# The residual sum ahead of the last layer norm in the FFN stage of a fused post-norm decoder layer

A Trainium2 kernel in raw Bass, reviewed for correctness before it was run.

## The reference

~~~python
import numpy as np
import jax
import jax.numpy as jnp
def _softmax(x, axis=-1):
    return jax.nn.softmax(x, axis=axis)
def _gelu(x):
    return jax.nn.gelu(x, approximate=True)
def _silu(x):
    return jax.nn.silu(x)
def _sigmoid(x):
    return jax.nn.sigmoid(x)
def _layernorm(x, axis=-1, eps=1e-05):
    m = jnp.mean(x, axis=axis, keepdims=True)
    v = jnp.var(x, axis=axis, keepdims=True)
    return (x - m) / jnp.sqrt(v + eps)
def _scatter_add(tgt, idx, src, axis=0):
    return tgt.at[idx].add(src)
def _segment_sum(src, seg, n):
    return jax.ops.segment_sum(src, seg, n)
kernel_name = 'mk_decoder_postln_d1_seqx_r8_95b9ea'
def setup_inputs(seed: int=0):
    np.random.seed(seed)
    _w = jnp.asarray
    def _rec_inputs():
        import jax
        import jax.numpy as jnp
        _rk = jax.random.key(seed)
        x = -0.0003929 + 0.9999 * jax.random.normal(jax.random.fold_in(_rk, 1), (16, 56, 256), jnp.float32)
        _lenS = 56 - jax.random.randint(jax.random.fold_in(_rk, 7), (16,), 0, max(1, 56 // 4) + 1, jnp.int32)
        _lenS2 = 1500 - jax.random.randint(jax.random.fold_in(_rk, 8), (16,), 0, max(1, 1500 // 4) + 1, jnp.int32)
        _ctx_2048P = jax.random.normal(jax.random.fold_in(_rk, 11), (16, 16, 256), jnp.float32)
        _ctx_2048c = jax.random.dirichlet(jax.random.fold_in(_rk, 511), 0.3 * jnp.ones((16,), jnp.float32), (16, 1500))
        _ctx_2048t = jnp.einsum('bsk,bkd->bsd', _ctx_2048c, _ctx_2048P)
        _ctx_2048t = _ctx_2048t * jax.lax.rsqrt(jnp.mean(jnp.square(_ctx_2048t)) + 1e-12) * 0.953939
        ctx_2048 = -0.000514642 + 1.00011 * (_ctx_2048t + 0.3 * jax.random.normal(jax.random.fold_in(_rk, 611), (16, 1500, 256), jnp.float32))
        _validS = jnp.arange(56)[None, :] < _lenS[:, None]
        _validS2 = jnp.arange(1500)[None, :] < _lenS2[:, None]
        _causal = jnp.tril(jnp.ones((56, 56), dtype=bool))
        mask_BxS2_ik0 = jnp.where(jnp.broadcast_to(_validS2[:, :], (16, 1500)), 0, 1).astype(jnp.int32)
        return (x, ctx_2048, mask_BxS2_ik0)
    x, ctx_2048, mask_BxS2_ik0 = _rec_inputs()
    def _L0_attn_setup():
        import jax, jax.numpy as jnp
        import numpy as np
        import math
        HIDDEN = 256
        NUM_HEADS = 16
        NUM_KV_HEADS = 8
        HEAD_DIM = HIDDEN // NUM_HEADS
        ROPE_THETA = 1000000.0
        SPARSITY_RATIO = 0.5
        VISION_SPARSITY_RATIO = 0.4
        BATCH = 2
        SEQ = 256
        def rotate_half(x):
            h = x.shape[-1] // 2
            return jnp.concatenate([-x[..., h:], x[..., :h]], axis=-1)
        key = jax.random.key(seed)
        ks = jax.random.split(key, 12)
        s = 1.0 / math.sqrt(HIDDEN)
        return {'hidden_states': jax.random.normal(ks[0], (BATCH, SEQ, HIDDEN), jnp.float32), 'Wq': jax.random.normal(ks[1], (HIDDEN, NUM_HEADS * HEAD_DIM), jnp.float32) * s, 'bq': jax.random.normal(ks[2], (NUM_HEADS * HEAD_DIM,), jnp.float32) * 0.01, 'Wk': jax.random.normal(ks[3], (HIDDEN, NUM_KV_HEADS * HEAD_DIM), jnp.float32) * s, 'bk': jax.random.normal(ks[4], (NUM_KV_HEADS * HEAD_DIM,), jnp.float32) * 0.01, 'Wv': jax.random.normal(ks[5], (HIDDEN, NUM_KV_HEADS * HEAD_DIM), jnp.float32) * s, 'bv': jax.random.normal(ks[6], (NUM_KV_HEADS * HEAD_DIM,), jnp.float32) * 0.01, 'Wo': jax.random.normal(ks[7], (NUM_HEADS * HEAD_DIM, HIDDEN), jnp.float32) * s, 'bo': jax.random.normal(ks[8], (HIDDEN,), jnp.float32) * 0.01, 'Wr': jax.random.normal(ks[9], (HIDDEN, NUM_HEADS), jnp.float32) * s, 'br': jax.random.normal(ks[10], (NUM_HEADS,), jnp.float32) * 0.01}
    _L0_attn_all = _L0_attn_setup()
    _L0_attn_in = {k: v for k, v in _L0_attn_all.items() if k in ('Wq', 'bq', 'Wk', 'bk', 'Wv', 'bv', 'Wo', 'bo', 'Wr', 'br')}
    del _L0_attn_all
    def _L0_xattn_setup():
        import jax, jax.numpy as jnp
        import numpy as np
        import math
        H = 256
        NH = 16
        HD = H // NH
        EPS_LN = 1e-05
        RES_SCALE_MAX = 0.3
        def _nan_clean(x, lim=10000.0):
            return jnp.nan_to_num(x, nan=0.0, posinf=lim, neginf=-lim)
        key = jax.random.key(seed)
        ks = jax.random.split(key, 12)
        B, S, T = (4, 256, 32)
        std = 1.0 / math.sqrt(H)
        return {'hidden_states': jax.random.normal(ks[0], (B, S, H), jnp.float32), 'audio_tokens': jax.random.normal(ks[1], (B, T, H), jnp.float32), 'attention_mask': jax.random.randint(ks[2], (B, T), 0, 2, jnp.int32), 'Wq': jax.random.normal(ks[3], (H, H), jnp.float32) * std, 'bq': jnp.zeros((H,), jnp.float32), 'Wk': jax.random.normal(ks[4], (H, H), jnp.float32) * std, 'bk': jnp.zeros((H,), jnp.float32), 'Wv': jax.random.normal(ks[5], (H, H), jnp.float32) * std, 'bv': jnp.zeros((H,), jnp.float32), 'Wo': jax.random.normal(ks[6], (H, H), jnp.float32) * std, 'bo': jnp.zeros((H,), jnp.float32), 'ln_gamma': jnp.ones((H,), jnp.float32), 'ln_beta': jnp.zeros((H,), jnp.float32), 'residual_scale': jnp.float32(0.05)}
    _L0_xattn_all = _L0_xattn_setup()
    _L0_xattn_in = {k: v for k, v in _L0_xattn_all.items() if k in ('Wq', 'bq', 'Wk', 'bk', 'Wv', 'bv', 'Wo', 'bo', 'ln_gamma', 'ln_beta', 'residual_scale')}
    del _L0_xattn_all
    def _L0_ffn_setup():
        import jax, jax.numpy as jnp
        import numpy as np
        EPS_NORM = 1e-06
        EPS_Q = 1e-08
        QB = 127.0
        def _ternary_quantize(w):
            scale = jnp.maximum(jnp.mean(jnp.abs(w)), EPS_Q)
            w_q = jnp.clip(jnp.round(w / scale), -1.0, 1.0)
            return (w_q, scale)
        def _activation_quant(x):
            gamma = jnp.maximum(jnp.max(jnp.abs(x), axis=-1, keepdims=True), EPS_Q)
            x_q = jnp.clip(jnp.round(x * QB / gamma), -QB, QB)
            return (x_q, gamma / QB)
        def _rmsnorm(x, weight):
            out = x * jax.lax.rsqrt(jnp.mean(x * x, axis=-1, keepdims=True) + EPS_NORM)
            return out * weight
        key = jax.random.key(seed)
        dim, expansion = (256, 4)
        hidden = dim * expansion
        B, S = (4, 512)
        k1, k2, k3 = jax.random.split(key, 3)
        x = jax.random.normal(k1, (B, S, dim), dtype=jnp.float32)
        weight_up = jax.random.normal(k2, (hidden, dim), dtype=jnp.float32) * 0.02
        weight_down = jax.random.normal(k3, (dim, hidden), dtype=jnp.float32) * 0.02
        norm_weight = jnp.ones((dim,), dtype=jnp.float32)
        gamma = jnp.full((dim,), 1e-05, dtype=jnp.float32)
        return {'x': x, 'weight_up': weight_up, 'weight_down': weight_down, 'norm_weight': norm_weight, 'gamma': gamma}
    _L0_ffn_all = _L0_ffn_setup()
    _L0_ffn_in = {k: v for k, v in _L0_ffn_all.items() if k in ('weight_up', 'weight_down', 'norm_weight', 'gamma')}
    del _L0_ffn_all
    return {'x': x, 'ctx_2048': ctx_2048, 'mask_BxS2_ik0': mask_BxS2_ik0, 'L0_attn_Wq': _L0_attn_in['Wq'], 'L0_attn_bq': _L0_attn_in['bq'], 'L0_attn_Wk': _L0_attn_in['Wk'], 'L0_attn_bk': _L0_attn_in['bk'], 'L0_attn_Wv': _L0_attn_in['Wv'], 'L0_attn_bv': _L0_attn_in['bv'], 'L0_attn_Wo': _L0_attn_in['Wo'], 'L0_attn_bo': _L0_attn_in['bo'], 'L0_attn_Wr': _L0_attn_in['Wr'], 'L0_attn_br': _L0_attn_in['br'], 'L0_xattn_Wq': _L0_xattn_in['Wq'], 'L0_xattn_bq': _L0_xattn_in['bq'], 'L0_xattn_Wk': _L0_xattn_in['Wk'], 'L0_xattn_bk': _L0_xattn_in['bk'], 'L0_xattn_Wv': _L0_xattn_in['Wv'], 'L0_xattn_bv': _L0_xattn_in['bv'], 'L0_xattn_Wo': _L0_xattn_in['Wo'], 'L0_xattn_bo': _L0_xattn_in['bo'], 'L0_xattn_ln_gamma': _L0_xattn_in['ln_gamma'], 'L0_xattn_ln_beta': _L0_xattn_in['ln_beta'], 'L0_xattn_residual_scale': _L0_xattn_in['residual_scale'], 'L0_ffn_weight_up': _L0_ffn_in['weight_up'], 'L0_ffn_weight_down': _L0_ffn_in['weight_down'], 'L0_ffn_norm_weight': _L0_ffn_in['norm_weight'], 'L0_ffn_gamma': _L0_ffn_in['gamma']}
def reference(x, ctx_2048, mask_BxS2_ik0, L0_attn_Wq, L0_attn_bq, L0_attn_Wk, L0_attn_bk, L0_attn_Wv, L0_attn_bv, L0_attn_Wo, L0_attn_bo, L0_attn_Wr, L0_attn_br, L0_xattn_Wq, L0_xattn_bq, L0_xattn_Wk, L0_xattn_bk, L0_xattn_Wv, L0_xattn_bv, L0_xattn_Wo, L0_xattn_bo, L0_xattn_ln_gamma, L0_xattn_ln_beta, L0_xattn_residual_scale, L0_ffn_weight_up, L0_ffn_weight_down, L0_ffn_norm_weight, L0_ffn_gamma):
    import jax
    import jax.numpy as jnp
    def _L0_attn_ref(hidden_states, Wq, bq, Wk, bk, Wv, bv, Wo, bo, Wr, br):
        import jax, jax.numpy as jnp
        import numpy as np
        import math
        HIDDEN = 256
        NUM_HEADS = 16
        NUM_KV_HEADS = 8
        HEAD_DIM = HIDDEN // NUM_HEADS
        ROPE_THETA = 1000000.0
        SPARSITY_RATIO = 0.5
        VISION_SPARSITY_RATIO = 0.4
        BATCH = 2
        SEQ = 256
        def rotate_half(x):
            h = x.shape[-1] // 2
            return jnp.concatenate([-x[..., h:], x[..., :h]], axis=-1)
        bsz, q_len, _ = hidden_states.shape
        q = (hidden_states @ Wq + bq).reshape(bsz, q_len, NUM_HEADS, HEAD_DIM).transpose(0, 2, 1, 3)
        k = (hidden_states @ Wk + bk).reshape(bsz, q_len, NUM_KV_HEADS, HEAD_DIM).transpose(0, 2, 1, 3)
        v = (hidden_states @ Wv + bv).reshape(bsz, q_len, NUM_KV_HEADS, HEAD_DIM).transpose(0, 2, 1, 3)
        pos = jnp.arange(q_len, dtype=jnp.float32)
        inv_freq = 1.0 / ROPE_THETA ** (jnp.arange(0, HEAD_DIM, 2, dtype=jnp.float32) / HEAD_DIM)
        freqs = pos[:, None] * inv_freq[None, :]
        emb = jnp.concatenate([freqs, freqs], axis=-1)
        cos = jnp.cos(emb)[None, None, :, :]
        sin = jnp.sin(emb)[None, None, :, :]
        q = q * cos + rotate_half(q) * sin
        k = k * cos + rotate_half(k) * sin
        n_rep = NUM_HEADS // NUM_KV_HEADS
        k = jnp.repeat(k, n_rep, axis=1)
        v = jnp.repeat(v, n_rep, axis=1)
        routing = jax.nn.sigmoid(hidden_states @ Wr + br).transpose(0, 2, 1)
        ratio = VISION_SPARSITY_RATIO if q_len > 64 else SPARSITY_RATIO
        topk = max(1, min(int(q_len * ratio), q_len))
        _, idx = jax.lax.top_k(routing, topk)
        mask = jax.vmap(jax.vmap(lambda i: jnp.zeros((q_len,), bool).at[i].set(True)))(idx)
        scores = jnp.einsum('bhqd,bhkd->bhqk', q, k) / math.sqrt(HEAD_DIM)
        sparse = jnp.where(mask[:, :, None, :], scores, -jnp.inf)
        probs = jax.nn.softmax(sparse.astype(jnp.float32), axis=-1).astype(q.dtype)
        out = jnp.einsum('bhqk,bhkd->bhqd', probs, v)
        out = out.transpose(0, 2, 1, 3).reshape(bsz, q_len, NUM_HEADS * HEAD_DIM)
        return out @ Wo + bo
    def _L0_xattn_ref(hidden_states, audio_tokens, attention_mask, Wq, bq, Wk, bk, Wv, bv, Wo, bo, ln_gamma, ln_beta, residual_scale):
        import jax, jax.numpy as jnp
        import numpy as np
        import math
        H = 256
        NH = 16
        HD = H // NH
        EPS_LN = 1e-05
        RES_SCALE_MAX = 0.3
        def _nan_clean(x, lim=10000.0):
            return jnp.nan_to_num(x, nan=0.0, posinf=lim, neginf=-lim)
        B, S, _ = hidden_states.shape
        T = audio_tokens.shape[1]
        hs = _nan_clean(hidden_states).astype(jnp.float32)
        at = _nan_clean(audio_tokens).astype(jnp.float32)
        def proj(x, W, b, L):
            y = x @ W.T + b
            return y.reshape(B, L, NH, HD).transpose(0, 2, 1, 3)
        q = _nan_clean(proj(hs, Wq, bq, S))
        k = _nan_clean(proj(at, Wk, bk, T))
        v = _nan_clean(proj(at, Wv, bv, T))
        scale = max(math.sqrt(HD), 1e-08)
        scores = jnp.einsum('bhsd,bhtd->bhst', q, k) / scale
        scores = jnp.clip(scores, -50.0, 50.0)
        scores = jnp.nan_to_num(scores, nan=0.0, posinf=50.0, neginf=-50.0)
        attend = (attention_mask.astype(jnp.float32) > 0.5)[:, None, None, :]
        scores = jnp.where(attend, scores, -10000.0)
        scores = jnp.clip(scores, -50.0, 50.0)
        probs = jax.nn.softmax(scores, axis=-1)
        probs = jnp.nan_to_num(probs, nan=0.0, posinf=1.0, neginf=0.0)
        probs = probs / (probs.sum(axis=-1, keepdims=True) + 1e-08)
        ctx = jnp.einsum('bhst,bhtd->bhsd', probs, v)
        ctx = ctx.transpose(0, 2, 1, 3).reshape(B, S, H)
        delta = _nan_clean(ctx @ Wo.T + bo)
        rs = jnp.clip(residual_scale, 0.0, RES_SCALE_MAX)
        delta = rs * delta
        mu = delta.mean(axis=-1, keepdims=True)
        var = jnp.mean((delta - mu) ** 2, axis=-1, keepdims=True)
        delta = (delta - mu) / jnp.sqrt(var + EPS_LN) * ln_gamma + ln_beta
        return delta
    def _L0_ffn_ref(x, weight_up, weight_down, norm_weight, gamma):
        import jax, jax.numpy as jnp
        import numpy as np
        EPS_NORM = 1e-06
        EPS_Q = 1e-08
        QB = 127.0
        def _ternary_quantize(w):
            scale = jnp.maximum(jnp.mean(jnp.abs(w)), EPS_Q)
            w_q = jnp.clip(jnp.round(w / scale), -1.0, 1.0)
            return (w_q, scale)
        def _activation_quant(x):
            gamma = jnp.maximum(jnp.max(jnp.abs(x), axis=-1, keepdims=True), EPS_Q)
            x_q = jnp.clip(jnp.round(x * QB / gamma), -QB, QB)
            return (x_q, gamma / QB)
        def _rmsnorm(x, weight):
            out = x * jax.lax.rsqrt(jnp.mean(x * x, axis=-1, keepdims=True) + EPS_NORM)
            return out * weight
        residual = x
        xn = _rmsnorm(x, norm_weight)
        w_up_q, s_up = _ternary_quantize(weight_up)
        w_down_q, s_down = _ternary_quantize(weight_down)
        x_q, s_x = _activation_quant(xn)
        h = jnp.einsum('bsd,hd->bsh', x_q * s_x, w_up_q * s_up)
        h = jax.nn.silu(h)
        out = jnp.einsum('bsh,dh->bsd', h, w_down_q * s_down)
        return residual + out * gamma
    x = _layernorm(x + _L0_attn_ref(x, L0_attn_Wq, L0_attn_bq, L0_attn_Wk, L0_attn_bk, L0_attn_Wv, L0_attn_bv, L0_attn_Wo, L0_attn_bo, L0_attn_Wr, L0_attn_br), axis=-1)
    x = _layernorm(x + _L0_xattn_ref(x, ctx_2048, mask_BxS2_ik0, L0_xattn_Wq, L0_xattn_bq, L0_xattn_Wk, L0_xattn_bk, L0_xattn_Wv, L0_xattn_bv, L0_xattn_Wo, L0_xattn_bo, L0_xattn_ln_gamma, L0_xattn_ln_beta, L0_xattn_residual_scale), axis=-1)
    x = _layernorm(x + _L0_ffn_ref(x, L0_ffn_weight_up, L0_ffn_weight_down, L0_ffn_norm_weight, L0_ffn_gamma), axis=-1)
    return x
_drawn_inputs = setup_inputs
def setup_inputs(seed=0):
    import zlib
    import numpy as np
    out = dict(_drawn_inputs(seed))
    spreads = {'L0_xattn_bq': (0.0, 0.268),
     'L0_xattn_bk': (0.0, 2.0),
     'L0_xattn_bv': (0.0, 0.1),
     'L0_xattn_bo': (0.0, 0.1),
     'L0_xattn_ln_gamma': (1.0, 0.2),
     'L0_xattn_ln_beta': (0.0, 0.1),
     'L0_ffn_norm_weight': (1.0, 0.6),
     'L0_ffn_gamma': (9.999999747378752e-06, 0.6)}
    factors = {'L0_attn_bq': 30.515,
     'L0_attn_bk': 63.346,
     'L0_attn_bv': 7.412,
     'L0_attn_bo': 8.0,
     'L0_ffn_weight_up': 200.0,
     'L0_ffn_weight_down': 200.0}
    for name, (base, spread) in spreads.items():
        noise = np.random.default_rng([zlib.crc32(name.encode()), seed]).standard_normal(out[name].shape)
        drawn = base * np.exp(spread * noise) if base else spread * noise
        out[name] = jnp.asarray(drawn.astype(out[name].dtype))
    for name, factor in factors.items():
        out[name] = (out[name] * factor).astype(out[name].dtype)
    return out
~~~

## The kernel before

This version gave wrong values:

~~~text
output 0 (16, 56, 256): relative error 2.651e-02 (under 2e-2 is asked for); farthest at (11, 1, 205): 0.8070912957191467 for 1.133176326751709
~~~

Parts that the change does not touch are left out, as marked.

~~~python
from contextlib import ExitStack
import numpy as np
import concourse.bass as bass
from concourse import mybir
F32 = mybir.dt.float32
F32R = mybir.dt.float32r
BF16 = mybir.dt.bfloat16
I32 = mybir.dt.int32
ALU = mybir.AluOpType
ACT = mybir.ActivationFunctionType
AX = mybir.AxisListType
B, SEQ, D = 16, 56, 256
CTX = 1500
NH, HD = 16, 16
NKV = 8
HID = 1024
TOPK = SEQ // 2
TILES = B // 2
SLOT = 64
KD = D // 128
CT = 125
NT = CTX // CT
NCH = 3
CH = CTX // NCH
TPC = NT // NCH
QUAD = 4 * SEQ
HQ = 2 * QUAD
SCALE = float(HD) ** -0.5
CLIP = 50.0
EXP_MAX = float(np.exp(np.float64(CLIP)))
EXP_MIN = float(np.exp(np.float64(-CLIP)))
NEG = -1e30
MAGIC = 1.5 * 2.0 ** 23
QB = 127.0
R_BQK, R_BO1, R_BO2, R_LNG, R_LNB, R_NW, R_FG = 0, 384, 640, 896, 1152, 1408, 1664
R_ALL = 1920
C_BV1, C_BQ2, C_BK2, C_BV2, C_BR, C_RS = 0, 2, 6, 8, 10, 11
C_ALL = 12
K_ID, K_D8, K_D4, K_DJ, K_DH, K_COS, K_SIN = 0, 128, 136, 140, 142, 158, 174
K_ALL = 190
# ... lines 41 to 45 left out
def build(nc, x, xT, ctxT, mask, w_qk, w_v, w_r, w_o, w_q2, w_k2, w_v2, w_o2, w_up, w_down,
          rows, cols, consts, out):
    with ExitStack() as ctx:
        def sb(name, shape, dt=F32):
            return ctx.enter_context(nc.sbuf_tensor(name, shape, dt))
        def sem(name):
            return ctx.enter_context(nc.semaphore(name))
        SC = ctx.enter_context(nc.psum_tensor("SC", [128, 2, 2, 512], F32))
        ACC = ctx.enter_context(nc.psum_tensor("ACC", [128, 2, 512], F32))
        W0 = ctx.enter_context(nc.psum_tensor("W0", [128, 512], F32))
        W1 = ctx.enter_context(nc.psum_tensor("W1", [128, 512], F32))
        W = [W0, W1]
# ... lines 58 to 136 left out
        dl = cut(D)
        xb3 = cut(D)
        x2 = cut(D)
        xn = cut(D)
        xq = cut(D // 2).bitcast(BF16)
# ... lines 142 to 581 left out
        def _(ge):
# ... lines 583 to 586 left out
            with ge.Fori(0, TILES) as t:
                ge.wait_ge(negm_ready, t + 1)
                ge.tensor_tensor(drop[:, :, :], spread(negm[:, :], 1, NH), spread(dh[0:64, :], 2, SEQ),
                                 ALU.mult).then_inc(drop_ready, 1)
                ge.wait_ge(y1_veps, t + 1)
                ge.tensor_tensor(rstd, veps, half[:, :], ALU.pow).then_inc(y1_rstd, 1)
# ... lines 593 to 596 left out
            def attend(n, par, prep0=True, prep1=True):
                for i in range(NT):
# ... lines 599 to 604 left out
                    if i >= 1:
# ... lines 606 to 608 left out
                        first = p2[0] if i == 1 else psum2
                        ge.tensor_tensor(psum2, first, p2[i % 3], ALU.add)\
                          .then_inc(p2_added, 1)
            for c in range(NCH):
# ... lines 613 to 625 left out
        def _(ve):
            ve.wait_ge(const_in, 64)
            ve.tensor_copy(ident_b[:, :], ident)
            ve.memset(mark[:, :], 0.0)
            ve.tensor_scalar(nbr[:, :], cc[:, C_BR:C_BR + 1], -1.0, None, ALU.mult).then_inc(set_cols, 1)
            ve.tensor_scalar(rs[:, :], cc[:, C_RS:C_RS + 1], 0.0, 0.3, ALU.max, ALU.min).then_inc(set_cols, 1)
            ve.tensor_scalar(mbias[:, :], mski, 0.5, None, ALU.is_gt).then_inc(set_mask, 1)
            ve.wait_ge(set_mask, 1)
            ve.tensor_scalar(mscale[:, :], mbias[:, :], SCALE, None, ALU.mult)
            ve.tensor_scalar(mbias[:, :], mbias[:, :], CLIP, -CLIP, ALU.mult, ALU.add).then_inc(set_mask, 1)
            for hi, lo, r, arrived in ((wk_hi, wk_lo, wk_raw, wk_in), (wv_hi, wv_lo, wv_raw, wv_in)):
                ve.wait_ge(arrived, 16)
# ... lines 638 to 641 left out
            for i, (r, arrived) in enumerate(((up_raw, wup_in), (down_raw, wdn_in))):
                ve.wait_ge(arrived, 16)
                ve.tensor_reduce(wsum[:, i:i + 1], r, AX.X, ALU.add, apply_absolute_value=True)\
                  .then_inc(wq_abs, 1)
            ve.wait_ge(wq_sum, 1)
            ve.tensor_scalar(wscale[:, :], W0[:, 0:2], 1.0 / (D * HID), 1e-8, ALU.mult, ALU.max)\
              .then_inc(wq_mean, 1)
            ve.wait_ge(wq_mean, 1)
            ve.reciprocal(winv[:, :], wscale[:, :]).then_inc(wq_inv, 1)
            ve.tensor_scalar(sgam[:, :], rc[:, R_FG:R_FG + D], wscale[:, 1:2], None, ALU.mult)
            ve.wait_ge(wq_inv, 1)
            for i, (r, o) in enumerate(((up_raw, wup), (down_raw, wdn))):
                ve.tensor_scalar(r, r, winv[:, i:i + 1], MAGIC, ALU.mult, ALU.add).then_inc(wq_scaled, 1)
                ve.wait_ge(wq_scaled, i + 1)
                ve.tensor_scalar(r, r, -MAGIC, 1.0, ALU.add, ALU.min).then_inc(wq_round, 1)
                ve.wait_ge(wq_round, i + 1)
                ve.tensor_scalar(o[:, :, :].rearrange("p k n -> p (k n)"), r, -1.0, None, ALU.max)\
                  .then_inc(wq_done, 1)
            def wait_apart(semaphore, value):
                ve.wait_ge(semaphore, value)
                ve.tensor_copy(mark[:, 1:2], mark[:, 0:1])
            def stage1(t):
                ve.wait_ge(qk_ready, t + 1)
                ve.tensor_tensor(qk, W0[:, 0:384], rc[:, R_BQK:R_BQK + 384], ALU.add).then_inc(qk_biased, 1)
                ve.wait_ge(qk_biased, t + 1)
                heads = "p (h d) -> p h d"
                q3, c3, r3 = (a.rearrange(heads, d=HD) for a in (qk, rcos, qkr))
                cos = kc[:, K_COS:K_COS + HD]
                ve.tensor_tensor(c3, q3, spread(cos, 1, 24), ALU.mult).then_inc(rope_cos, 1)
                for h in range(2):
                    o, i = (slice(0, 8), slice(8, 16))[::1 - 2 * h]
                    ve.tensor_tensor(r3[:, :, o], q3[:, :, i],
                                     spread(kc[:, K_SIN + o.start:K_SIN + o.stop], 1, 24), ALU.mult)\
                      .then_inc(rope_sin, 1)
                ve.wait_ge(rope_cos, t + 1)
                ve.wait_ge(rope_sin, t * 2 + 2)
                ve.tensor_tensor(qkr, qkr, rcos, ALU.add).then_inc(roped, 1)
                ve.wait_ge(er_ready, t + 1)
                for b in range(2):
                    ve.tensor_tensor(
                        vbd[:, b, :, :].rearrange("p g (j d) -> p g j d", j=2),
                        spread(W1[:, 128 + 128 * b:256 + 128 * b].rearrange(
                            "p (g d) -> p g d", d=HD), 2, 2),
                        spread(spread(dj, 2, HD), 1, NKV), ALU.mult).then_inc(vbd_ready, 1)
                ve.tensor_scalar(er[0:64, :], er[0:64, :], 1.0, None, ALU.add).then_inc(sig_plus, 1)
                ve.wait_ge(sig_plus, t + 1)
                ve.reciprocal(sg[0][0:64, 0:SEQ], er[0:64, 0:SEQ]).then_inc(sig_ready, 1)
                wait_apart(sig_ready, t + 1)
                cur = 0
                for r in range(4):
                    nxt = 1 + r % 2
                    ve.max(m8[0:64, :], sg[cur][0:64, :]).then_inc(top8, 1)
                    wait_apart(top8, t * 4 + (r + 1))
                    ve.match_replace(sg[nxt][0:64, :], m8[0:64, :], sg[cur][0:64, :], -1.0)\
                      .then_inc(top8_out, 1)
                    wait_apart(top8_out, t * 4 + (r + 1))
                    cur = nxt
                ve.tensor_scalar(negm[:, :], sg[cur][0:64, 0:SEQ], 0.0, NEG, ALU.is_ge, ALU.mult)\
                  .then_inc(negm_ready, 1)
                ve.wait_ge(x_in, t * 16 + 16)
                ve.tensor_tensor(xb, xt, rc[:, R_BO1:R_BO1 + D], ALU.add).then_inc(xb_ready, 1)
                ve.wait_ge(kT_ready, t + 1)
                for b in range(2):
                    ve.tensor_tensor(kbd[:, b, :].rearrange("p (g k) -> p g k", g=NKV),
                                     spread(W1[:, SLOT * b:SLOT * b + SEQ], 1, NKV),
                                     spread(d8, 2, SEQ), ALU.mult).then_inc(kbd_ready, 1)
                for j in range(2):
                    ve.wait_ge(s1_ready, t * 2 + (j + 1))
                    s3 = W[j][:, 0:NKV * SEQ].rearrange("p (g k) -> p g k", g=NKV)
                    ve.tensor_reduce(st_max[:, 8 * j:8 * j + 8], s3, AX.X, ALU.max).then_inc(s1_max, 1)
                    ve.wait_ge(s1_max, t * 2 + (j + 1))
                    ve.tensor_tensor(pe4[:, :, j, :], s3, spread(st_max[:, 8 * j:8 * j + 8], 2, SEQ),
                                     ALU.subtract).then_inc(s1_sub, 1)
                ve.wait_ge(p1_exp, t + 1)
                ve.tensor_reduce(st_sum, pe3, AX.X, ALU.add).then_inc(p1_sum, 1)
                ve.wait_ge(p1_sum, t + 1)
                ve.reciprocal(st_rec, st_sum).then_inc(p1_rec, 1)
                ve.wait_ge(p1_rec, t + 1)
                ve.tensor_tensor(pe3, pe3, spread(st_rec, 2, SEQ), ALU.mult).then_inc(p1_norm, 1)
                ve.wait_ge(pT_ready, t * 2 + 2)
                ve.tensor_copy(pT[:, 4:8, :].rearrange("p g n -> p (g n)"), W1[:, :])\
                  .then_inc(pT_copied, 1)
                ve.wait_ge(o1_ready, t + 1)
                ve.tensor_tensor(y1, W1[:, 0:D], xb, ALU.add).then_inc(y1_ready, 1)
                ve.wait_ge(y1_ready, t + 1)
                ve.bn_stats(stats, y1).then_inc(y1_stats, 1)
                wait_apart(y1_stats, t + 1)
                ve.bn_aggr(aggr, stats).then_inc(y1_aggr, 1)
                ve.wait_ge(y1_aggr, t + 1)
                ve.tensor_scalar(veps, aggr[:, 1:2], 1e-5, None, ALU.add).then_inc(y1_veps, 1)
                ve.wait_ge(y1_rstd, t + 1)
                ve.tensor_scalar(y1, y1, aggr[:, 0:1], rstd, ALU.subtract, ALU.mult).then_inc(x1_ready, 1)
                ve.wait_ge(x1_ready, t * 2 + 1)
                ve.tensor_copy(x1_all[:, bass.ds(t, 1), :].rearrange("p o n -> p (o n)"), y1)\
                  .then_inc(x1_ready, 1)
            ve.wait_ge(wq_done, 2)
            ve.memset(pe, 0.0).then_inc(den_read, 1)
            ve.memset(sg[0][0:64, SEQ:SEQ + 4], 2.0)
            with ve.Fori(0, TILES) as t:
                stage1(t)
            def split_high(m, par, c):
                ve.wait_ge(c_in[c], m * 16 + 16)
                ve.tensor_copy(chi[:, c, :, :], craw[:, (par * NCH + c) % 2, :, :]).then_inc(chi_ready, 1)
            def keys_low(m, par, k):
                c, r = k // TPC, k % TPC
                if r >= 2:
                    return
                ve.wait_ge(khi_ready, m * 12 + (4 * c + 2 * r + 2))
                for h in range(2):
                    here, there = slice(64 * h, 64 * h + 64), slice(64 - 64 * h, 128 - 64 * h)
                    lo = ve.scalar_tensor_tensor(
                        kst[par][there, 2 * r + h, CH * c:CH * c + CH], W[r][here, 0:CH],
                        cc[here, C_BK2 + r:C_BK2 + r + 1],
                        kst[par][here, 2 * r + h, CH * c:CH * c + CH].bitcast(F32),
                        ALU.add, ALU.subtract)
                lo.then_inc(k_ready, 1)
            def queries(n, t, b, par, step):
                src = q2_all[:, bass.ds(t, 1), :, SLOT * b:SLOT * b + SEQ].rearrange("p o q n -> p (o q) n")
                if step == 0:
                    ve.tensor_copy(qh[:, :, :], src).then_inc(qh_ready, 1)
                elif step == 1:
                    ve.wait_ge(qh_ready, n + 1)
                    ve.tensor_tensor(ql[:, :, :], src, qh[:, :, :].bitcast(F32), ALU.subtract)\
                      .then_inc(ql_ready, 1)
                else:
                    part = (qh, ql)[step - 2]
                    ve.wait_ge(ql_ready, n + 1)
                    ve.tensor_tensor(qbd[par][step - 2][:, :, :, :],
                                     spread(part[:, :, :].bitcast(F32), 2, 4),
                                     spread(spread(d4, 2, SEQ), 1, 4), ALU.mult).then_inc(qbd_ready, 1)
            def attend(n, t, b, t_next, b_next, prep0=True, prep1=True):
                par = b
                for i in range(NT):
                    ve.wait_ge(p2_exp, n * NT + (i + 1))
                    ve.tensor_scalar(p2[i % 3], p2[i % 3], EXP_MAX, EXP_MIN, ALU.min, ALU.max)\
                      .then_inc(p2_clip, 1)
                    if i == 0 and prep0:
                        split_high(n + 1, 1 - par, 2)
                    if i == 4 and prep1:
                        split_high(n + 2, par, 0)
                    if i == 8 and prep1:
                        split_high(n + 2, par, 1)
                    if prep0:
                        if 5 <= i < 9:
                            queries(n + 1, t_next, b_next, 1 - par, i - 5)
                        keys_low(n + 1, 1 - par, i)
                ve.wait_ge(pv_done, n * NT + NT)
                ve.tensor_copy(accs.rearrange("p (a n) -> p a n", a=2), ACC[:, :, 0:QUAD]).then_inc(acc_copied, 1)
                ve.wait_ge(den_ready, n + 1)
                ve.reciprocal(rec2, W0[:, 0:HQ]).then_inc(den_read, 1)
                ve.wait_ge(den_read, n + 2)
                h4 = "p (a h q) -> p a h q"
                ve.tensor_tensor(recm.rearrange(h4, a=2, h=4), rec2.rearrange(h4, a=2, h=4),
                                 spread(spread(d4, 2, SEQ), 1, 2), ALU.mult).then_inc(den_masked, 1)
                ve.wait_ge(den_masked, n + 1)
                ve.wait_ge(acc_copied, n + 1)
                ve.tensor_tensor(accm, accs, recm, ALU.mult).then_inc(acc_scaled, 1)
                wait_apart(acc_scaled, n + 1)
                ve.tensor_reduce(oT_all[:, :, bass.ds(t, 1), SLOT * b:SLOT * b + SEQ].rearrange(
                                     "p a o q -> p (a o) q"),
                                 accm.rearrange("p (a h q) -> p a q h", a=2, h=4), AX.X, ALU.add)\
                  .then_inc(o2_ready, 1)
            for c in range(NCH):
                split_high(0, 0, c)
            for s in range(4):
                queries(0, 0, 0, 0, s)
            for k in range(NT):
                keys_low(0, 0, k)
            for c in range(2):
                ve.wait_ge(v_ready, TPC * (c + 1))
                split_high(1, 1, c)
            with ve.Fori(0, TILES - 1) as t:
                attend(t * 2, t, 0, t, 1)
                attend(t * 2 + 1, t, 1, t + 1, 0)
            attend(B - 2, TILES - 1, 0, TILES - 1, 1, prep1=False)
            attend(B - 1, TILES - 1, 1, None, None, prep0=False, prep1=False)
            K3 = 20
            def stage3(t):
                done = [0]
                def then(ins):
                    done[0] += 1
                    ins.then_inc(d3_steps, 1)
                    wait_apart(d3_steps, t * K3 + done[0])
                def layer_norm(o, v, s):
                    then(ve.bn_stats(stats3, v))
                    then(ve.bn_aggr(small[:, 6:8], stats3))
                    ve.tensor_scalar(small[:, 1:2], small[:, 7:8], 1e-5, None, ALU.add).then_inc(v3_ready, 1)
                    ve.wait_ge(pow_done, t * 4 + (s + 1))
                    return ve.tensor_scalar(o, v, small[:, 6:7], small[:, 2:3], ALU.subtract, ALU.mult)
                ve.tensor_tensor(xb3, x1_all[:, bass.ds(t, 1), :].rearrange("p o n -> p (o n)"),
                                 rc[:, R_LNB:R_LNB + D], ALU.add)
                ve.wait_ge(d3_ready, t + 1)
                then(ve.tensor_tensor(dl, W0[:, 0:D], rc[:, R_BO2:R_BO2 + D], ALU.add))
                then(ve.tensor_scalar(dl, dl, rs[:, :], None, ALU.mult))
                then(layer_norm(dl, dl, 0))
                then(ve.tensor_tensor(dl, dl, rc[:, R_LNG:R_LNG + D], ALU.mult))
                then(ve.tensor_tensor(x2, dl, xb3, ALU.add))
                then(layer_norm(x2, x2, 1))
                then(ve.tensor_tensor_reduce(xn, x2, x2, 1.0, 0.0, ALU.mult, ALU.add, small[:, 0:1]))
                ve.tensor_scalar(small[:, 1:2], small[:, 0:1], 1.0 / D, 1e-6, ALU.mult, ALU.add)\
                  .then_inc(v3_ready, 1)
                ve.wait_ge(pow_done, t * 4 + 3)
                then(ve.scalar_tensor_tensor(xn, x2, small[:, 2:3], rc[:, R_NW:R_NW + D], ALU.mult, ALU.mult))
                then(ve.tensor_reduce(small[:, 3:4], xn, AX.X, ALU.max, apply_absolute_value=True))
                then(ve.tensor_scalar(small[:, 3:4], small[:, 3:4], 1e-8, None, ALU.max))
                then(ve.reciprocal(small[:, 4:5], small[:, 3:4]))
                then(ve.tensor_scalar(xn, xn, QB, small[:, 4:5], ALU.mult, ALU.mult))
                ve.tensor_scalar(small[:, 5:6], small[:, 3:4], 0.5 / QB, wscale[:, 0:1], ALU.mult, ALU.mult)
                ve.tensor_scalar(xq, xn, MAGIC, -MAGIC, ALU.add, ALU.add).then_inc(xq_ready, 1)
                ve.wait_ge(z_ready, t * 2 + 2)
                ve.scalar_tensor_tensor(th, th, 1.0, z_half, ALU.add, ALU.mult).then_inc(h_ready, 1)
                ve.wait_ge(hThi_ready, t + 1)
                ve.tensor_tensor(hT_lo.rearrange("p (a k) n -> p a (k n)", a=2), SC[:, 1, :, :],
                                 hT_hi.bitcast(F32).rearrange("p (a k) n -> p a (k n)", a=2),
                                 ALU.subtract).then_inc(hTlo_ready, 1)
                ve.wait_ge(dn_ready, t + 1)
                then(ve.tensor_tensor(xb3, ACC[:, 0, 0:D], sgam[:, :], ALU.mult))
                then(ve.tensor_tensor(x2, x2, xb3, ALU.add))
                layer_norm(y3, x2, 3).then_inc(y3_ready, 1)
                assert done[0] == K3, done[0]
                ve.wait_ge(y_out, t * 32 + 32)
            with ve.Fori(0, TILES) as t:
                stage3(t)
def kernel(**inputs):
    import concourse.bacc as bacc
    from concourse.bass_utils import run_bass_kernel_spmd
    a = {k: np.asarray(v) for k, v in inputs.items()}
    def padded(rows):
        o = np.zeros((B, SLOT, rows.shape[-1]), np.float32)
        o[:, :SEQ] = rows
        return o.reshape(TILES, 2 * SLOT, rows.shape[-1])
    order = np.concatenate([np.arange(HD) + HD * h for j in range(2) for h in range(j, NH, 2)])
    x = padded(a["x"])
    quads = np.concatenate([np.arange(64 * q, 64 * q + 64) for q in range(4) for _ in range(2)])
    twice = np.concatenate([np.arange(HD) + HD * (h // 2) for h in range(NH)])
    w_r = np.zeros((D, 32), np.float32)
    w_r[:, :NH] = a["L0_attn_Wr"]
    rows = np.concatenate([
        a["L0_attn_bq"][order], a["L0_attn_bk"], a["L0_attn_bo"], a["L0_xattn_bo"],
        a["L0_xattn_ln_gamma"], a["L0_xattn_ln_beta"], a["L0_ffn_norm_weight"], a["L0_ffn_gamma"]])
    cols = np.zeros((128, C_ALL), np.float32)
    cols[:, C_BV1:C_BV1 + 2] = a["L0_attn_bv"][twice].reshape(2, 128).T
    cols[:, C_BQ2:C_BQ2 + 4] = a["L0_xattn_bq"][quads].reshape(4, 128).T
    cols[:, C_BK2:C_BK2 + 2] = a["L0_xattn_bk"].reshape(2, 128).T
    cols[:, C_BV2:C_BV2 + 2] = a["L0_xattn_bv"].reshape(2, 128).T
    for b in range(2):
        cols[32 * b:32 * b + NH, C_BR] = a["L0_attn_br"]
    cols[:, C_RS] = a["L0_xattn_residual_scale"]
    p = np.arange(128)[:, None]
    consts = np.zeros((128, K_ALL), np.float32)
    consts[:, K_ID:K_ID + 128] = p == np.arange(128)
    consts[:, K_D8:K_D8 + 8] = p // HD == np.arange(8)
    consts[:, K_D4:K_D4 + 4] = (p // HD) % 4 == np.arange(4)
    consts[:, K_DJ:K_DJ + 2] = p // SLOT == np.arange(2)
    heads = np.concatenate([np.arange(j, NH, 2) for j in range(2)])
    consts[:64, K_DH:K_DH + NH] = p[:64] % 32 == heads
    inv_freq = (1.0 / np.float32(1000000.0) ** (np.arange(0, HD, 2, dtype=np.float32) / HD)).astype(np.float32)
    freqs = (np.arange(SEQ, dtype=np.float32)[:, None] * inv_freq).astype(np.float32)
    for b in range(2):
        r = slice(SLOT * b, SLOT * b + SEQ)
        consts[r, K_COS:K_COS + HD] = np.tile(np.cos(freqs), 2)
        consts[r, K_SIN:K_SIN + HD] = np.concatenate([-np.sin(freqs), np.sin(freqs)], 1)
    arrays = {
        "x": x,
        "xT": x.reshape(TILES * 128, D).T,
        "ctxT": a["ctx_2048"].transpose(0, 2, 1),
        "mask": a["mask_BxS2_ik0"].reshape(B * NT, CT).T,
        "w_qk": np.concatenate([a["L0_attn_Wq"][:, order], a["L0_attn_Wk"]], 1),
        "w_v": a["L0_attn_Wv"],
        "w_r": w_r,
        "w_o": a["L0_attn_Wo"],
        "w_q2": a["L0_xattn_Wq"].T[:, quads],
        "w_k2": a["L0_xattn_Wk"].T,
        "w_v2": a["L0_xattn_Wv"].T,
        "w_o2": a["L0_xattn_Wo"].T,
        "w_up": a["L0_ffn_weight_up"].T,
        "w_down": a["L0_ffn_weight_down"].T,
        "rows": rows,
        "cols": cols,
        "consts": consts,
    }
    nc = bacc.Bacc("TRN2", target_bir_lowering=False, num_devices=1)
    feeds, args = {}, []
    for name, v in arrays.items():
        v = np.ascontiguousarray(v)
        feeds[f"in_{name}"] = v
        args.append(nc.dram_tensor(f"in_{name}", v.shape, mybir.dt.from_np(v.dtype), kind="ExternalInput").ap())
    out = nc.dram_tensor("out", (B, SEQ, D), F32, kind="ExternalOutput").ap()
    build(nc, *args, out)
    r = run_bass_kernel_spmd(nc, [feeds], core_ids=[0])
    return r.results[0]["out"]
~~~

## The change

The reference's FFN block returns `residual + out * gamma`, and the layer then adds its own residual to that before the last layer norm, so the input stream enters the norm twice. The change makes the kernel's stage 3 form `2 * x2 + out * gamma`. It does so with one fused `scalar_tensor_tensor` in place of the plain add. The step count and the semaphore chain around it stay as they were.

~~~diff
--- before.py
+++ after.py
@@ -855,9 +855,9 @@
                                  hT_hi.bitcast(F32).rearrange("p (a k) n -> p a (k n)", a=2),
                                  ALU.subtract).then_inc(hTlo_ready, 1)
                 ve.wait_ge(dn_ready, t + 1)
                 then(ve.tensor_tensor(xb3, ACC[:, 0, 0:D], sgam[:, :], ALU.mult))
-                then(ve.tensor_tensor(x2, x2, xb3, ALU.add))
+                then(ve.scalar_tensor_tensor(x2, x2, 2.0, xb3, ALU.mult, ALU.add))
                 layer_norm(y3, x2, 3).then_inc(y3_ready, 1)
                 assert done[0] == K3, done[0]
                 ve.wait_ge(y_out, t * 32 + 32)
             with ve.Fori(0, TILES) as t:
~~~

## The check

The check is the build for the chip, then a run in the instruction-level simulator with its race detector on. The run must end, and the outputs must be finite and agree with the reference within bounds. The ways it can end:

A. it passes
B. a data race: two accesses to the same memory (SBUF, PSUM or DRAM) that nothing orders, a PSUM bank conflict among them
C. a semaphore race: a wait that different increments can meet, or an increment or clear that is not ordered with a wait and can change what the wait sees
D. deadlock or hang: instructions wait on each other for ever, whether the build finds the cycle, the simulator stops, or the run times out
E. NaN or inf turns up in an output or on the way
F. wrong values: finite, but they differ from the reference by more than the check allows
G. a read of memory that was never written or still holds another tile's data, or an access out of bounds
H. the build refuses the kernel: no space, an operand or instruction that the hardware rules do not allow, or a check of the builder such as low-precision accumulation
I. the chip stops the program with an error

## The review, before the run

**Formula.** `_L0_ffn_ref` returns `residual + out * gamma` with `residual = x`. The caller forms `_layernorm(x + _L0_ffn_ref(x, ...))`, so the last norm takes 2x + gamma·out. The old line gave x2 + gamma·out. In the new line `x2` is the second norm's output, written by `then(layer_norm(x2, x2, 1))`. No step before the sum overwrites it, because the RMS and quantisation steps write `xn`, `small` and `xq`.

**No compensating factor elsewhere in the shown code.** `sgam` is gamma times `wscale[:, 1:2]` and is not halved. `rows` and `w_down` are passed unscaled. The 0.5 in `small[:, 5:6]` belongs to silu(z) = (tanh(z/2) + 1)·z/2, which `scalar_tensor_tensor(th, th, 1.0, z_half, ALU.add, ALU.mult)` completes. Doubling x2 therefore does not count anything twice.

**Does the factor explain the old error?**
- The weights have standard deviation 4, so the mean |w| is about 3.19 and about 69% of ternary entries are nonzero.
- With the norm weights' rms near 1.43, z has std about 3.19·sqrt(256·0.69)·1.43 ≈ 61, and silu's rms is about 43.
- out is then about 3.19·sqrt(1024·0.69)·43 ≈ 3640.
- Times 1e-5 and gamma's rms of 1.43, the branch is about 0.052 against a unit-variance x2.
- After normalisation the missing residual costs about half of that, 0.026. The report says 2.651e-02.

Sampling of gamma and norm weights moves this estimate by perhaps 8%. Even at 0.022 the unexplained remainder in quadrature is about 0.015, still under 2e-2. The farthest element, off by 0.33, fits a column with a large gamma.

**Operand order.** The kernel already uses (out, in0, scalar, in1, op0, op1) in `scalar_tensor_tensor(xn, x2, small[:, 2:3], rc[...], ALU.mult, ALU.mult)`. The new call is therefore (x2·2.0) + xb3. The `th` line is a precedent for both an immediate scalar and an output equal to in0.

**Legality.** `x2` and `xb3` are separate `cut(D)` pieces, used here with the same full shape as in the old `tensor_tensor`. No new pair of start partitions appears, and no PSUM operand is added.

**Ordering.** `xb3` is written from `ACC[:, 0, 0:D]` inside `then(...)`, whose `wait_apart(d3_steps, ...)` holds the next Vector instruction until it has landed. The new instruction also sits inside `then`, so `bn_stats` waits for x2. Next trip's write of `xb3` follows those waits and `ve.wait_ge(y_out, t * 32 + 32)`. The ACC read and `dn_ready` are untouched.

**Counts.** The `then` calls are:
- 2 for bias and scale;
- 3 for norm 0;
- 2 for affine and residual;
- 3 for norm 1;
- 1 square-reduce;
- 5 for the xn scaling, absolute max, clamp, reciprocal and QB scaling;
- 2 for xb3 and x2;
- 2 for the last norm's statistics.

The total is 20, equal to `K3`, and the assert holds. `v3_ready` rises four times per trip against `pow_done` targets t*4+1 to t*4+4. Neither count changes.

**Numerics.** The last norm's variance becomes about 4 with eps 1e-5, exactly as in the reference. Doubling is exact in fp32. No inf or NaN can arise here.

**Rest of the kernel.** The earlier version ran to the value comparison, so build, ordering, termination and finiteness held for everything the change leaves alone. In the shown code, masked context keys get scale 0 and bias -50, matching the reference's clip. Norm 0 adds `R_LNB` through `xb3` and multiplies by `R_LNG`, also matching.

**Least trusted place.** A second, smaller value error could hide behind the old 2.65e-2, for example in top-k choices or quantisation ties. The estimate leaves room for one, but not for one above the bound.

Chances: A 94%, B 1%, C 0.3%, D 0.4%, E 0.3%, F 3%, G 0.3%, H 0.6%, I 0.1%.

Forecast: A

## The result

The version passed the check.

## Why

The earlier run and this one differ in a single line. The earlier run ended, was finite and missed the bound with a relative error of 2.651e-02. With that line changed, the version passed. So the missing residual kept the earlier version above 2e-2.

**The formula.** `_L0_ffn_ref` returns `residual + out * gamma` with `residual = x`. The caller then forms `_layernorm(x + _L0_ffn_ref(x, ...))`, so the last norm takes 2·x2 + gamma·out. The old `ve.tensor_tensor(x2, x2, xb3, ALU.add)` kept only one copy of x2. Scaled by its own spread, the reference is close to norm(x2 + e/2) and the old kernel to norm(x2 + e), where e is the branch. With e near 0.052 rms, the gap is about 0.026, close to the reported figure.

**Where the factor stands.** In `ve.scalar_tensor_tensor(x2, x2, 2.0, xb3, ALU.mult, ALU.add)` the immediate multiplies `x2`, and `xb3` is then added. Three slips nearby would have failed on values (none was run):
- With `x2` and `xb3` exchanged as inputs, the branch is doubled and the error grows to roughly 1.5·e, near 0.08.
- Doubling the whole sum leaves the error near 2.65e-2, because a layer norm removes a common factor.
- With the two ALU ops exchanged, the result is (x2 + 2)·xb3, which is not the sum at all.

**Order of the accesses.** The write of `xb3` from `ACC[:, 0, 0:D]` is wrapped in `then(...)`. That increments `d3_steps` and runs `wait_apart(d3_steps, t * K3 + done[0])` before the changed line. The new line is wrapped the same way, so `bn_stats` in `layer_norm(y3, x2, 3)` reads a finished `x2`. Without the wrapper, `bn_stats` would follow the write of `x2` with no wait. The build would stop first, since `assert done[0] == K3, done[0]` would see 19 against 20 (not run).

**Counts.** Stage 3 still makes 20 `then` calls a trip, and the waits use `t * K3 + done[0]`. `v3_ready` still rises four times a trip: three times from `layer_norm` and once from the RMS step. The new line touches neither semaphore's totals, so every later trip waits for the same values as before.

**Operands.** The new line reads the two tensors that the old add read and writes the same output. It adds no buffer and no PSUM operand. The kernel already uses both an immediate scalar and an output that is also the first input in `ve.scalar_tensor_tensor(th, th, 1.0, z_half, ALU.add, ALU.mult)`.

**What is not settled.** The relative error of the passing run is not shown, so the margin under 2e-2 is unknown. The 0.026 is an estimate from the input distributions, not a measurement. Smaller value errors from quantisation ties, top-k choices or the split matmuls may remain below the bound.

## On a chip

No chip run is shown, so the real accuracy of the `F32R` high/low matmul pairs and of the table-driven ScalarE functions stays open. The Trainium skill's page "VectorE: DVE Perf Modes" says that back-to-back Vector instructions do not make a read after a write safe without a semaphore or an instruction between. The code gives the changed line both through `wait_apart`.

## The review in hindsight

The forecast was right. The deciding step was to derive the expected input of the last norm from both the function and its caller, "so the last norm takes 2x + gamma·out", and then to size the gap from the weight distributions. Arriving at about 0.026 against the reported 2.651e-02 turned a plausible fix into an explanation of the size of the error. The remainder check in quadrature then addressed the main way to be wrong, a second error hiding behind the first.

The farthest element agrees with it too, a point the review left at "a column with a large gamma". Read as x2 + e against x2 + e/2, 0.807 for 1.133 gives e near -0.65. The largest of 256 gammas, expected near 5.4e-5, would make a branch with a spread near 0.2, and a draw of 3.3 spreads is ordinary over 896 rows; the gamma of column 205 itself is not printed.

One gap is small. The claim that no factor elsewhere compensates was made for the shown code only, as it says. The size of the earlier error is what covers the lines left out, since a hidden compensating factor would not have left a gap of that size.

## What to carry to other kernels

When a block returns its own residual and the caller adds another, write out what the norm receives before trusting the kernel's sum. Before accepting a one-line value fix, estimate the size of the error it removes and compare it with the reported error. If the two agree, work out in quadrature how large an error could still hide behind the estimate's uncertainty and compare that with the bound; if the estimate is much smaller, look for another fault. When swapping an instruction inside a counted semaphore chain, recount the increments and confirm that the new instruction keeps its wait.
